# A change to a kernel

A Trainium2 kernel in raw Bass. Each change is traced through the code before it is run; then its result is given, and at the end why.

## The inputs

From the reference program:

~~~python
kernel_name = 'mk_cond_seq_d4_seqx_r8_38a781'
~~~

The reference program's inputs, by name, type and shape:

~~~text
x: float32 [32, 128, 144]
cond_1152: float32 [32, 144]
L0_cond_w_adaln: float32 [144, 864]
L0_cond_b_adaln: float32 [864]
L0_cond_w_qkv: float32 [144, 432]
L0_cond_b_qkv: float32 [432]
L0_cond_w_proj: float32 [144, 144]
L0_cond_b_proj: float32 [144]
L0_cond_w_gate: float32 [144, 4]
L0_cond_w1: float32 [4, 144, 576]
L0_cond_b1: float32 [4, 576]
L0_cond_w2: float32 [4, 576, 144]
L0_cond_b2: float32 [4, 144]
L1_cond_W_qkv: float32 [144, 432]
L1_cond_b_qkv: float32 [432]
L1_cond_W_proj: float32 [144, 144]
L1_cond_b_proj: float32 [144]
L1_cond_W_fc1: float32 [144, 576]
L1_cond_b_fc1: float32 [576]
L1_cond_W_fc2: float32 [576, 144]
L1_cond_b_fc2: float32 [144]
L1_cond_W_ada: float32 [144, 864]
L1_cond_b_ada: float32 [864]
L2_cond_g1: float32 [1]
L2_cond_g2: float32 [1]
L2_cond_qkv_w: float32 [432, 144]
L2_cond_qkv_b: float32 [432]
L2_cond_qg: float32 [1]
L2_cond_kg: float32 [1]
L2_cond_proj_w: float32 [144, 144]
L2_cond_proj_b: float32 [144]
L2_cond_fc1_w: float32 [576, 144]
L2_cond_fc1_b: float32 [576]
L2_cond_fc2_w: float32 [144, 576]
L2_cond_fc2_b: float32 [144]
L2_cond_ada_w: float32 [864, 144]
L2_cond_ada_b: float32 [864]
L3_cond_qkv_w: float32 [144, 432]
L3_cond_qkv_b: float32 [432]
L3_cond_proj_w: float32 [144, 144]
L3_cond_proj_b: float32 [144]
L3_cond_fc1_w: float32 [144, 576]
L3_cond_fc1_b: float32 [576]
L3_cond_fc2_w: float32 [576, 144]
L3_cond_fc2_b: float32 [144]
L3_cond_ada_w: float32 [144, 864]
L3_cond_ada_b: float32 [864]
~~~

## The kernel

This version passes the check below. Parts that the changes do not touch are left out, as marked.

~~~python
import math
from contextlib import ExitStack
from functools import partial
import concourse.bass as bass
from concourse import mybir
F32 = mybir.dt.float32
F32R = mybir.dt.float32r
BF16 = mybir.dt.bfloat16
I32 = mybir.dt.int32
ALU = mybir.AluOpType
ACT = mybir.ActivationFunctionType
AX = mybir.AxisListType
B, T, C = 32, 128, 144
H, D = 16, 9
HID = 576
E = 4
L = 4
G = 4
NG = B // G
TG = G * T
CM = 128
CR_CH = C - CM
REM = 4 * CR_CH + 2
# ... lines 24 to 26 left out
TB = T // H
TOK_V = [96, 48]
MASK = -1e30
KT = HID // 128 + 1
TAIL = HID - 128 * (KT - 1)
PAD = 128 - TAIL
VS = D + 1
VW = H * VS + 32
CR = 64
# ... lines 36 to 39 left out
Y_OF = [E * 2, 2, 2, 2]
UNITS = 8
AHEAD = 5
# ... lines 43 to 56 left out
def turned_at(l, g):
    return 16 * l + 3 + g if g < 7 else None
# ... lines 59 to 63 left out
def prepared_mlp(l, g):
    m, nxt = 16 * l + 8, 16 * l + 16
# ... lines 66 to 74 stand in the diff
    l, which, g = k // 16, k % 16 // 8, k % 8
# ... lines 76 to 78 left out
def build(nc, io):
    ctx = ExitStack()
    with ctx:
        def sb(name, shape, dt=F32):
            return ctx.enter_context(nc.sbuf_tensor(name, shape, dt))
        def sem(name):
            return ctx.enter_context(nc.semaphore(name))
        X = sb("X", [T, B, C])
        ident = sb("ident", [128, 128])
        maskb = sb("maskb", [TB, 2, T], BF16)
        identb = sb("identb", [128, 128], BF16)
        masks = sb("masks", [128, 2])
        gains = sb("gains", [128, 4])
        g12 = sb("g12", [128, 2])
        mhalf = sb("mhalf", [128, G])
        si = sb("si", [128, B])
        sir = sb("sir", [CR_CH + 1, B])
        wqkv = sb("wqkv", [CM, L, 3 * C])
        wproj = sb("wproj", [CM, L, C])
        wfc1_t = sb("wfc1", [CM, E * HID + PAD])
        wfc1 = wfc1_t[:, 0:E * HID].rearrange("p (e n) -> p e n", e=E)
        wfc2 = sb("wfc2", [128, E, KT, C])
        wgate = sb("wgate", [CM, E])
        rqkv = sb("rqkv", [REM, L, 3 * C], F32R)
        rproj = sb("rproj", [REM, L, C], F32R)
        rfc1_t = sb("rfc1", [REM, E * HID + PAD], F32R)
        rfc1 = rfc1_t[:, 0:E * HID].rearrange("p (e n) -> p e n", e=E)
        rgate = sb("rgate", [REM - 2, E], F32R)
        modm = sb("modm", [CM, L, 4, B])
        modr = sb("modr", [REM - 2, L, 4, B])
# ... lines 109 to 117 left out
        hr = sb("hr", [REM, 3, TG], F32R)
        parts = sb("parts", [QK_ROWS, 3, 3, TG], BF16)
# ... lines 120 to 122 left out
        negm = sb("negm", [T, G, 2, 64], BF16)
        mT = sb("mT", [128, G, T], BF16)
        pick = sb("pick", [128, 8, T], BF16)
        prob = sb("prob", [T, 4, 512])
        V = sb("V", [T, 3, G, VW])
        OT = sb("OT", [128, 2, 4, T])
# ... lines 129 to 133 left out
        onr = sb("onr", [REM, TG], F32R)
# ... lines 135 to 146 left out
        prob_f = prob[:].rearrange("p a n -> p (a n)")
        hid_f = hid[:].rearrange("p k t -> p (k t)")
        def by_token(n):
# ... lines 150 to 167 stand in the diff
        bank = [ctx.enter_context(nc.psum_tensor(f"bank{i}", [128, 512], F32)) for i in range(8)]
        qk_scr = nc.dram_tensor("qk_scr", [2, 2, 3, D, H, TG], BF16, kind="Internal").ap()
# ... lines 170 to 181 stand in the diff
        q_g = [sem("q_g0"), sem("q_g1")]
        s_ada, s_ht, s_hr, s_qk, s_qt = sem("s_ada"), sem("s_ht"), sem("s_hr"), sem("s_qk"), sem("s_qt")
        s_v, s_sm, s_mt, s_st, s_pv = sem("s_v"), sem("s_sm"), sem("s_mt"), sem("s_st"), sem("s_pv")
        s_otok, s_ont, s_onr, s_pj = sem("s_otok"), sem("s_ont"), sem("s_onr"), sem("s_pj")
        s_fc1, s_y, s_lg, s_vt = sem("s_fc1"), sem("s_y"), sem("s_lg"), sem("s_vt")
        a_si, a_gt, a_ht, a_p1, a_qt = sem("a_si"), sem("a_gt"), sem("a_ht"), sem("a_p1"), sem("a_qt")
        a_sq, a_exp, a_v, a_ot, a_ont = sem("a_sq"), sem("a_exp"), sem("a_v"), sem("a_ot"), sem("a_ont")
        a_gelu, a_ha, a_oa, a_vt = sem("a_gelu"), sem("a_ha"), sem("a_oa"), sem("a_vt")
        d_set, d_wa, d_ws, d_mod, d_stat = sem("d_set"), sem("d_wa"), sem("d_ws"), sem("d_mod"), sem("d_stat")
        d_mv, d_hm, d_hr, d_rep = sem("d_mv"), sem("d_hm"), sem("d_hr"), sem("d_rep")
        d_r1, d_sm, d_mt, d_rec = sem("d_r1"), sem("d_sm"), sem("d_mt"), sem("d_rec")
        d_on, d_onr, d_gate, d_ss = sem("d_on"), sem("d_onr"), sem("d_gate"), sem("d_ss")
        d_nw, d_qn, d_top, d_cw, d_y = sem("d_nw"), sem("d_qn"), sem("d_top"), sem("d_cw"), sem("d_y")
# ... lines 195 to 200 stand in the diff
            chunks += [("qkv", l), ("proj", l)]
        NEAR = 2
        EARLY = len(chunks)
# ... lines 204 to 208 left out
        def staged(i):
            return i % NST if i < EARLY else i - EARLY
# ... lines 211 to 219 left out
        y_base = [8 * sum(Y_OF[:l]) for l in range(L + 1)]
        def operand(l, side, n, U, s, i):
# ... lines 222 to 226 left out
            at = (G * c + b) * TG
# ... lines 228 to 273 stand in the diff
                sp.dma_start(wfc1[:, at, :], w1[0:CM, :]).then_inc(done, 16)
                sp.dma_start(wfc2[:, at, 0:KT - 1, :], w2[0:128 * (KT - 1), :].rearrange("(k p) c -> p k c", p=128)) \
# ... lines 276 to 294 stand in the diff
                sp.dma_start(gbuf[:, i1 % 2, :, :].rearrange("t b c -> t (b c)"),
                             gate_scr[l, w, G * g:G * g + G, :].rearrange("b c -> (b c)").unsqueeze(0)
                             .to_broadcast([T, G * C])).then_inc(q_g[i1 % 2], 16)
            def write_parts(l, n):
# ... lines 299 to 302 left out
                for m in range(3):
# ... lines 304 to 306 left out
                    for side in range(2):
# ... lines 308 to 313 left out
                        if l < 3:
                            sp.dma_start(qk_scr[p, side, :, a:b].rearrange("a d h t -> (d h) a t"), src).then_inc(q_w, 16)
                            continue
                        for part in range(3):
                            sp.dma_start(tok_scr[p, side, :, :, part, a:b].rearrange("c b d h w -> (d h) (c b) w"),
# ... lines 319 to 328 stand in the diff
                    sp.wait_ge(s_v, CR + 2 * 26)
# ... lines 330 to 352 left out
            def masks_in():
                sp.wait_ge(s_st, CR + 16 * 24)
                sp.wait_ge(s_sm, CR + 16 * 24)
                for r in range(3):
                    for s in range(2):
                        for side in range(2):
                            row = 64 * s + KS
                            sp.dma_start(qk[row:row + TB, side, r].rearrange("r h t -> r (h t)")
                                         .rearrange("r (x t) -> r x t", t=T),
                                         maskb[:, side, :].unsqueeze(1).to_broadcast([TB, 8 * G, T])) \
                                .then_inc(q_mask, 16)
# ... lines 364 to 374 stand in the diff
                for g in range(8):
                    if g < 6:
                        write_parts(l, n0 + g + 2)
                        read_parts(l, n0 + g + 2)
# ... lines 379 to 389 stand in the diff
                    masks_in()
                for g in range(8):
# ... lines 392 to 401 left out
                    if l == 3:
# ... lines 403 to 409 stand in the diff
            sp.wait_ge(q_out, 16 * NG)
# ... lines 411 to 437 stand in the diff
                for b in range(G):
                    mm = pe.transpose(bank[o][:, T * b:T * b + T], xn[:, i % 2, b, 0:CM], ident[:])
                mm.then_inc(s_ht, 1)
# ... lines 441 to 450 left out
            def q_and_k(l, n, m, o):
                out = bank[o][0:QK_ROWS, :]
                if l == 2:
                    pe.wait_ge(d_qn, CR + 8 * (n - 16) + (8 if m else 4))
                    qs, _ = by_token(n)
                    for b in range(G):
                        mm = pe.transpose(out[:, T * b:T * b + T], qs[:, b, QK_ROWS * m:QK_ROWS * m + QK_ROWS], ident[:])
                    mm.then_inc(s_qk, 1)
                    return
                k = 16 * l + n % 8
                cols = slice(QK_ROWS * m, QK_ROWS * m + QK_ROWS)
                wait_normed(k)
                h, r = hT[:, slot_of(k), :], hr[:, slot_of(k), :]
                if l == 3:
                    h, r = (x.rearrange("c (b i y z) -> c y b i z", b=G, i=TB, y=4) for x in (h, r))
                pe.matmul(out, wqkv[:, l, cols], h, start=True, stop=False)
                pe.matmul(out, rqkv[:, l, cols], r, start=False, stop=True).then_inc(s_qk, 1)
# ... lines 468 to 497 left out
            def scores_for_max(l, U):
                n = U // UNITS
                pe.wait_ge(d_sm, CR + 2 * U)
                if U % UNITS == 0:
                    for s in range(2):
                        pe.wait_ge(q_r[n % 3][s], fetched(n))
                for i in range(4):
                    for s in range(2):
                        mm = pe.matmul(bank[s][:, T * i:T * i + T], operand(l, 0, n, U, s, i),
                                       operand(l, 1, n, U, s, i), start=True, stop=True)
                        if i == 3:
                            mm.then_inc(s_sm, 1)
# ... lines 510 to 550 left out
            def on_rem(n, o):
                pe.wait_ge(g_ox, CR + n + 1)
                for b in range(G):
# ... lines 554 to 559 stand in the diff
                    out, at = bank[o][:, C * (b % 2):C * (b % 2) + C], slice(T * b, T * b + T)
                    pe.matmul(out, OnT[:, at], wproj[:, l, :], start=True, stop=False)
                    mm = pe.matmul(out, onr[:, at], rproj[:, l, :], start=False, stop=True)
# ... lines 563 to 605 stand in the diff
                    pe.wait_ge(d_hm, CR + 4 * (NTH[m0 + 2] + 1))
                start_layer(l)
                for g in range(8):
                    n, m = n0 + g, m0 + g
                    new = turned_at(l, g)
                    for u in range(UNITS):
                        U = UNITS * n + u
# ... lines 613 to 728 left out
            def mlp(l):
# ... lines 730 to 832 left out
                def after_seq(g, b):
# ... lines 834 to 837 left out
                    if l == 1 and g in (4, 6):
                        n = N + (g - 4) // 2
                        o = 7 - b % 2
                        if b == 0:
                            pe.wait_ge(d_hm, CR + 4 * (NTH[first_of] + 1))
                        elif b == 1:
                            pe.wait_ge(a_ht, CR + 4 * (NTH[first_of] + 1))
# ... lines 845 to 850 stand in the diff
# ... lines 851 to 859 left out
                for g in range(8):
# ... lines 861 to 864 left out
                    for e in range(E if l == 0 else 1):
                        f0 = fc1_base[l] + FC1_OF[l] * g + KT * e
                        for t in range(KT):
                            first(e, f0, h, (t,))
                            if e == 0:
# ... lines 870 to 876 stand in the diff
                            project(l, N - 1, 1, 7)
                if l == 1:
                    pe.wait_ge(d_hm, CR + 4 * (NTH[M + 2] + 1))
# ... lines 880 to 882 left out
                    for b in range(G):
                        if b < 2:
                            pe.wait_ge(d_r1, CR + 3 * (N + 1) + 2 + b)
# ... lines 886 to 895 stand in the diff
        @block.scalar
        def _(act):
# ... lines 898 to 900 left out
# ... lines 901 to 906 stand in the diff
                                   scale=modm[:, l, 2 * w + 1, at:at + 1], bias=modm[:, l, 2 * w, at:at + 1]) \
                        .then_inc(a_ht, 1)
# ... lines 909 to 962 left out
            def out_rem(n, o):
                act.wait_ge(s_onr, CR + n + 1)
                act.wait_ge(d_onr, CR + n)
                act.activation(ohi[:], bank[o][0:REM - 2, :], ACT.Copy).then_inc(a_oa, 1)
# ... lines 967 to 986 stand in the diff
                    n, m = n0 + g, m0 + g
                    new = turned_at(l, g)
                    q0 = 2 if l == 2 else 0
                    for u in range(UNITS):
                        U = UNITS * n + u
# ... lines 992 to 1018 left out
            def mlp(l):
# ... lines 1020 to 1068 left out
                if l == 1:
                    part1(N + 1, 1, 7)
                    part1(N + 1, 2, 6)
# ... lines 1072 to 1093 stand in the diff
                n = WIDTH[what]
                rows = REM - 2 if what == "gate" else REM
                if i < EARLY:
                    dve.wait_ge(q_st[i % NST],
                                sum((16 if chunks[x][0] == "gate" else 32) for x in range(i % NST, i + 1, NST)))
                else:
                    dve.wait_ge(q_late[i - EARLY], 32)
                st = stage[0:rows, staged(i), 0:n]
                out = rgate[:] if what == "gate" else SPLIT[what][:, slot(what, k), :]
                dve.wait_ge(d_ws, CR + (i if i < EARLY else i + 1))
                dve.tensor_copy(wtmp[0:rows, 0:n], st).then_inc(d_wa, 1)
                dve.wait_ge(d_wa, CR + i + 1)
                dve.scalar_tensor_tensor(out, wtmp[0:rows, 0:n].bitcast(F32), masks[0:rows, 1:2], st,
                                         ALU.mult, ALU.add).then_inc(d_ws, 1)
# ... lines 1108 to 1110 left out
            def stats(k, seqs=range(G)):
                i, g = NTH[k], k % 8
                if k >= 8:
                    dve.wait_ge(g_x, CR + 2 * (k - 7))
                dve.wait_ge(d_mv, CR + 4 * i)
                for b in seqs:
                    dve.bn_stats(stat[:, b, :], X[:, G * g + b, :]).then_inc(d_stat, 1)
                if i >= 2:
                    dve.wait_ge(*normal(ORDER[i - 2]))
                for b in seqs:
                    dve.wait_ge(d_stat, CR + 4 * i + b + 1)
                    dve.bn_aggr(mv[:, i % 2, b, :], stat[:, b, :]).then_inc(d_mv, 1)
            def normalise(k):
                i, l, g = NTH[k], k // 16, k % 8
                p = i % 2
                dve.wait_ge(g_rs, CR + i + 1)
                dve.wait_ge(d_mv, CR + 4 * (i + 1))
                dve.wait_ge(s_hr, CR + i - 1)
                dve.wait_ge(s_ht, CR + i - 1)
                for b in range(G):
                    x = X[:, G * g + b, :]
                    if l == 2:
                        dve.tensor_scalar(xn[:, p, b, :], x, rstd[:, p, b:b + 1], None, ALU.mult).then_inc(d_xn, 1)
                    else:
                        dve.tensor_scalar(xn[:, p, b, :], x, mv[:, p, b, 0:1], rstd[:, p, b:b + 1],
                                          ALU.subtract, ALU.mult).then_inc(d_xn, 1)
# ... lines 1137 to 1193 left out
            def head_max(l, U, s):
                n, u = U // UNITS, U % UNITS
                b = u // 2
                dve.wait_ge(s_sm, CR + 2 * U + s + 1)
                if u % 2 == 0 and s == 0:
                    dve.wait_ge(s_mt, CR + U // 2 - 3)
                dve.tensor_reduce(negm[:, b, s, 4 * (u % 2):4 * (u % 2) + 4],
                                  bank[s][:].rearrange("q (h k) -> q h k", k=T),
                                  AX.X, ALU.max, negate=True).then_inc(d_sm, 1)
# ... lines 1203 to 1228 left out
                return bank[o][:, 0:2 * C].rearrange("t (b c) -> t b c", b=2)
# ... lines 1230 to 1255 stand in the diff
                    n, m = n0 + g, m0 + g
                    new = turned_at(l, g)
                    nxt = turned_at(l, g + 1) if g < 6 else 16 * l + 8 + g - 4
                    q0 = 2 if l == 2 else 0
                    for u in range(UNITS):
                        U = UNITS * n + u
# ... lines 1262 to 1324 left out
            def mlp(l):
                m0, N = 16 * l + 8, 8 * l + 8
                def experts(g, e, q):
# ... lines 1328 to 1331 left out
                    for b in (2 * q, 2 * q + 1):
                        y = bank[4 + q][:, C * (b % 2):C * (b % 2) + C]
                        w = cw[:, b, e:e + 1]
                        if e == 0:
                            ins = dve.tensor_scalar(acc[:, b, :], y, w, None, ALU.mult)
# ... lines 1337 to 1342 stand in the diff
                        normed(4 * N - 1)
# ... lines 1344 to 1370 left out
                    if g == 0:
                        for q in range(2):
                            dve.wait_ge(s_pj, CR + 2 * N - 1 + q)
# ... lines 1374 to 1382 stand in the diff
                        gated(i1, q, acc[:, 2 * q:2 * q + 2, :] if l == 0 else pair_of(4 + q))
                if l == 1:
                    rest1(N + 1, 1, 7)
# ... lines 1386 to 1432 stand in the diff
            for l in range(1, L):
# ... lines 1434 to 1436 left out
        def _(pool):
            for x in (g_zero, g_set, g_ra, g_rb, g_rc, g_rd, g_rs, g_xn, g_xr, g_p2, g_p3, g_x, g_ew, g_ox):
                pool.sem_inc(x, CR)
            def prepare(k):
                factor(k)
                rows(k)
                copies(k)
# ... lines 1444 to 1479 left out
            def copies(k):
                i = NTH[k]
                p = i % 2
                pool.wait_ge(*normal(k))
                pool.wait_ge(s_hr, CR + i - 1)
                pool.tensor_copy(xr[:, p], xn[:, p, :, CM:C].unsqueeze(2).to_broadcast([T, G, 4, CR_CH])).then_inc(g_xr, 1)
# ... lines 1486 to 1496 left out
            def add_to_x(i1):
                g = i1 % 8
                for q in range(2):
                    pool.wait_ge(d_gate, CR + 2 * i1 + q + 1)
                    x = X[:, G * g + 2 * q:G * g + 2 * q + 2, :]
                    pool.tensor_tensor(x, x, gx[:, q, :, :], ALU.add).then_inc(g_x, 1)
# ... lines 1503 to 1514 stand in the diff
                    prepare(3)
# ... lines 1516 to 1561 left out
            pool.wait_ge(g_zero, CR + 1)
# ... lines 1563 to 1569 stand in the diff
class Inputs:
    pass
def kernel(**inputs):
# ... lines 1573 to 1577 left out
    def put(name, a):
        a = np.ascontiguousarray(a)
        arrays["in_" + name] = a
        return nc.dram_tensor("in_" + name, list(a.shape), F32, kind="ExternalInput").ap()
# ... lines 1582 to 1584 left out
    io = Inputs()
    io.x = given("x")
    io.cT = given("cond_1152", turned=True)
    io.ident = put("ident", np.eye(128, dtype=np.float32))
    masks = np.zeros((128, 2), np.float32)
    masks[CR_CH:2 * CR_CH, 0] = masks[3 * CR_CH:4 * CR_CH, 0] = -1.0
    masks[2 * CR_CH:4 * CR_CH, 1] = masks[REM - 1, 1] = -1.0
    io.masks = put("masks", masks)
    own = np.arange(T)[None, :] // 4 % TB == np.arange(TB)[:, None]
    io.block_mask = put("block_mask", np.stack([np.where(own, 0.0, MASK), own], axis=1).astype(np.float32))
    io.gains = [given("L2_cond_" + x) for x in ("g1", "g2", "qg", "kg")]
    ada = [("L0_cond_w_adaln", "L0_cond_b_adaln"), ("L1_cond_W_ada", "L1_cond_b_ada"),
           ("L2_cond_ada_w", "L2_cond_ada_b"), ("L3_cond_ada_w", "L3_cond_ada_b")]
# ... lines 1598 to 1616 left out
    ada, qkv, proj = pairs(ada, 2), qkv_pairs(qkv), pairs(proj, 2)
# ... lines 1618 to 1622 left out
    io.ada_w, io.ada_b = [w for w, _ in ada], [b for _, b in ada]
    io.qkv_w, io.proj_w = [w for w, _ in qkv], [w for w, _ in proj]
    io.gate_w = given("L0_cond_w_gate")
    def rest(what, k):
        if what == "gate":
            return io.gate_w[CM:C, :], None
        w, b = {"qkv": qkv, "proj": proj, "fc1": fc1}[what][k]
        return w[CM:C, :], b
    io.rest = rest
    io.mlp = lambda k: (fc1[k][0], fc2[k][0], fc2[k][1])
    io.out = nc.dram_tensor("out", [B, T, C], F32, kind="ExternalOutput").ap()
# ... lines 1634 to 1636 left out
~~~

## The check

Each version is built for the chip and then run in the instruction-level simulator with its race detector on. The run must end, and the outputs must be finite and agree with the reference within bounds. A version can fail by a data race, a semaphore race, a deadlock, NaN or inf, wrong values, a read of memory that it has not written, or a refusal by the build. The simulator fills memory that was never written with NaN and refuses most reads of bytes that still belong to an earlier tile.

## Change 1, to the kernel above

~~~diff
--- before.py
+++ after.py
@@ -66,9 +66,9 @@
     if l == L - 1:
         return {1: [m + 4], 2: [m + 5], 3: [m + 6], 4: [m + 7]}.get(g, [])
     return {0: [], 1: [m + 4], 2: [nxt], 3: [m + 5], 4: [m + 6, nxt + 1], 5: [m + 7], 6: [nxt + 2], 7: [nxt + 3]}[g]
-BY_POOL = [k for l in range(L) for k in ([0, 1, 2, 3] if l == 0 else []) + [turned_at(l, g) for g in range(1, 7)]
+BY_POOL = [k for l in range(L) for k in ([3] if l == 0 else []) + [turned_at(l, g) for g in range(1, 7)]
            + [16 * l + 10, 16 * l + 11]]
-BY_DVE = [k for l in range(L) for g in range(8) for k in prepared_mlp(l, g)]
+BY_DVE = [0, 1, 2] + [k for l in range(L) for g in range(8) for k in prepared_mlp(l, g)]
 NTH_POOL = {k: i for i, k in enumerate(BY_POOL)}
 NTH_DVE = {k: i for i, k in enumerate(BY_DVE)}
 def slot_of(k):
@@ -150,18 +150,21 @@
             room = prob_f if n < 18 else hid_f
             return (room[:, 0:G * 2 * C].rearrange("t (b n) -> t b n", b=G),
                     room[:, G * 2 * C:(G + 2) * 2 * C].rearrange("t (b n) -> t b n", b=2))
-        maskf = prob_f[0:TB, 0:2 * T].rearrange("p (a t) -> p a t", a=2)
+        wfc2_f = wfc2[:].rearrange("p e k c -> p (e k c)")
+        maskf = wfc2_f[0:TB, L * C:L * C + 2 * T].rearrange("p (a t) -> p a t", a=2)
+        gsb = wfc2_f[0:2 * B, 0:L * C].rearrange("b (l n) -> b l n", l=L)
         vt = [wfc1[0:TOK_V[0], E - 1, 0:TG], wfc2[0:TOK_V[1], E - 1].rearrange("p k c -> p (k c)")[:, 0:TG]]
         rt = wfc2[:, E - 1].rearrange("p k c -> p (k c)")[:, TG:TG + G * 2 * H].rearrange("t (b h) -> t b h", b=G)
         def turned_v(n):
             room = qk[0:G * D, n - 24, 2].rearrange("p h t -> p (h t)").bitcast(F32) if n < 26 else hid_f[0:G * D]
             return room[:, 0:H * T]
-        gsb = parts[0:B].rearrange("p m a t -> p (m a t)").bitcast(F32)[:, 0:L * 2 * C].rearrange("b (l n) -> b l n", l=L)
         qk_f = qk[:].rearrange("p a r h t -> p (a r h t)").bitcast(F32)
-        ada = qk_f[:, 0:L * 6 * C].rearrange("p (l n) -> p l n", l=L)
-        adar = qk_f[0:CR_CH + 1, L * 6 * C:2 * L * 6 * C].rearrange("p (l n) -> p l n", l=L)
-        ada4 = qk_f[:, 2 * L * 6 * C:2 * L * 6 * C + 2 * 2 * 4 * 4 * CR_CH] \
-            .rearrange("p (a k n) -> p a k n", a=4, k=4)
+        at1, at2 = 4 * TG, 16 * TG
+        ada = qk_f[:, at1:at1 + L * 6 * C].rearrange("p (l n) -> p l n", l=L)
+        adar = qk_f[0:CR_CH + 1, at2:at2 + L * 6 * C].rearrange("p (l n) -> p l n", l=L)
+        mods_m = qk_f[0:2 * B, at1 + L * 6 * C:at1 + L * 6 * C + 2 * CM].rearrange("b (s c) -> b s c", s=2)
+        mods_r = qk_f[0:2 * B, at2 + L * 6 * C:at2 + L * 6 * C + 2 * (REM - 2)] \
+            .rearrange("b (s k c) -> b s k c", s=2, c=CR_CH)
         NST = 3
         wtmp = hid_f[0:REM, NST * HID:NST * HID + HID].bitcast(F32R)
         stage = hid_f[0:REM, 0:NST * HID].rearrange("p (s n) -> p s n", s=NST)
@@ -170,12 +173,14 @@
         tok_scr = nc.dram_tensor("tok_scr", [2, 2, 4, G, 3, D, H, 32], BF16, kind="Internal").ap()
         v_scr = nc.dram_tensor("v_scr", [2, 4, G, D, H, 32], F32, kind="Internal").ap()
         gate_scr = nc.dram_tensor("gate_scr", [L, 2, B, C], F32, kind="Internal").ap()
-        q_c, q_x0, q_x1, q_w0 = sem("q_c"), sem("q_x0"), sem("q_x1"), sem("q_w0")
+        q_si, q_id, q_c, q_w0 = sem("q_si"), sem("q_id"), sem("q_c"), sem("q_w0")
+        q_wp = sem("q_wp")
+        q_x, q_x3 = [sem(f"q_x{i}") for i in range(3)], sem("q_x3")
         q_ada = [sem(f"q_ada{l}") for l in range(L)]
         q_w1 = sem("q_w1")
         q_st = [sem(f"q_st{i}") for i in range(NST)]
         q_late, q_w2 = [sem(f"q_late{i}") for i in range(L - 1)], sem("q_w2")
-        q_gs, q_out = sem("q_gs"), sem("q_out")
+        q_gs, q_out = [sem(f"q_gs{l}") for l in range(L)], sem("q_out")
         q_w = sem("q_w")
         q_r = [[sem(f"q_r{r}{s}") for s in range(2)] for r in range(3)]
         q_vw, q_vr, q_mask = sem("q_vw"), sem("q_vr"), sem("q_mask")
@@ -195,6 +200,7 @@
         g_zero, g_set, g_ra, g_rb, g_rc = sem("g_zero"), sem("g_set"), sem("g_ra"), sem("g_rb"), sem("g_rc")
         g_rd, g_rs, g_xn, g_xr, g_p2, g_p3 = sem("g_rd"), sem("g_rs"), sem("g_xn"), sem("g_xr"), sem("g_p2"), sem("g_p3")
         g_x, g_ew, g_ox, d_xn = sem("g_x"), sem("g_ew"), sem("g_ox"), sem("d_xn")
+        s_mod, d_ms = sem("s_mod"), sem("d_ms")
         block = ctx.enter_context(nc.Block())
         chunks = [("qkv", 0), ("proj", 0), ("gate", 0)] + [("fc1", L - 1 + e) for e in range(E)]
         for l in range(1, L):
@@ -228,46 +234,35 @@
             return tile.rearrange("r h t -> r (h t)")[:, at + i:at + TG:4]
         @block.sync
         def _(sp):
-            def load_chunk(i):
+            def load_chunk(i, q=sp):
                 what, k = chunks[i]
                 n = WIDTH[what]
                 done = q_st[i % NST] if i < EARLY else q_late[i - EARLY]
                 if NST <= i < EARLY:
                     sp.wait_ge(d_ws, CR + i - NST + 1)
                 src, bias = io.rest(what, k)
-                sp.dma_start(stage[0:4 * CR_CH, staged(i), 0:n], src.unsqueeze(0).to_broadcast([4, CR_CH, n])) \
+                q.dma_start(stage[0:4 * CR_CH, staged(i), 0:n], src.unsqueeze(0).to_broadcast([4, CR_CH, n])) \
                     .then_inc(done, 16)
                 if bias is not None:
-                    sp.dma_start(stage[4 * CR_CH:REM, staged(i), 0:n], bias.unsqueeze(0).to_broadcast([2, n])) \
+                    q.dma_start(stage[4 * CR_CH:REM, staged(i), 0:n], bias.unsqueeze(0).to_broadcast([2, n])) \
                         .then_inc(done, 16)
-            sp.dma_start(si[:], io.cT[0:CM]).then_inc(q_c, 16)
-            sp.wait_ge(d_set, CR + 1)
-            sp.dma_start(sir[0:CR_CH], io.cT[CM:C]).then_inc(q_c, 16)
-            sp.dma_start(ident[:], io.ident).then_inc(q_c, 16)
-            sp.dma_start(masks[:], io.masks).then_inc(q_c, 16)
-            sp.dma_start(maskf, io.block_mask).then_inc(q_c, 16)
-            for i, a in enumerate(io.gains):
-                sp.dma_start(gains[:, i:i + 1], a.unsqueeze(0).to_broadcast([128, 1])).then_inc(q_c, 16)
-            sp.dma_start(ada[:, 0, :], io.ada_w[0][0:CM, :]).then_inc(q_ada[0], 16)
-            sp.dma_start(adar[0:CR_CH, 0, :], io.ada_w[0][CM:C, :]).then_inc(q_ada[0], 16)
-            sp.dma_start(adar[CR_CH:CR_CH + 1, 0, :], io.ada_b[0].unsqueeze(0)).then_inc(q_ada[0], 16)
-            xv = io.x.rearrange("b t c -> t b c")
-            sp.dma_start(X[:, 0:2 * G, :], xv[:, 0:2 * G, :]).then_inc(q_x0, 16)
-            sp.dma_start(wqkv[:, 0, :], io.qkv_w[0][0:CM, :]).then_inc(q_w0, 16)
-            sp.dma_start(wproj[:, 0, :], io.proj_w[0][0:CM, :]).then_inc(q_w0, 16)
-            for i in range(NEAR):
-                load_chunk(i)
-            for l in range(1, L):
+            def load_ada(l):
                 sp.dma_start(ada[:, l, :], io.ada_w[l][0:CM, :]).then_inc(q_ada[l], 16)
                 sp.dma_start(adar[0:CR_CH, l, :], io.ada_w[l][CM:C, :]).then_inc(q_ada[l], 16)
                 sp.dma_start(adar[CR_CH:CR_CH + 1, l, :], io.ada_b[l].unsqueeze(0)).then_inc(q_ada[l], 16)
-            sp.dma_start(X[:, 2 * G:B, :], xv[:, 2 * G:B, :]).then_inc(q_x1, 16)
-            for l in range(L):
+            def save_gates(l):
                 sp.wait_ge(a_gt, CR + l + 1)
-                sp.dma_start(gate_scr[l].rearrange("w b c -> b w c"), gsb[:, l, :].rearrange("b (w c) -> b w c", w=2)) \
-                    .then_inc(q_gs, 16)
-            for i in range(NEAR, NST + NEAR):
-                load_chunk(i)
+                sp.dma_start(gate_scr[l].rearrange("w b c -> (w b) c"), gsb[:, l, :]).then_inc(q_gs[l], 16)
+            xv = io.x.rearrange("b t c -> t b c")
+            load_ada(0)
+            sp.dma_start(X[:, 0:G, :], xv[:, 0:G, :]).then_inc(q_x[0], 16)
+            load_chunk(0)
+            sp.dma_start(wqkv[:, 0, :], io.qkv_w[0][0:CM, :]).then_inc(q_w0, 16)
+            sp.dma_start(X[:, G:2 * G, :], xv[:, G:2 * G, :]).then_inc(q_x[1], 16)
+            load_ada(1)
+            sp.dma_start(X[:, 2 * G:3 * G, :], xv[:, 2 * G:3 * G, :]).then_inc(q_x[2], 16)
+            load_ada(2)
+            load_ada(3)
             def load_mlp(k, done):
                 w1, w2, b2 = io.mlp(k)
                 at = slot("fc1", k)
@@ -276,19 +271,21 @@
                     .then_inc(done, 16)
                 sp.dma_start(wfc2[0:TAIL, at, KT - 1, :], w2[128 * (KT - 1):HID, :]).then_inc(done, 16)
                 sp.dma_start(wfc2[TAIL:TAIL + 1, at, KT - 1, :], b2.unsqueeze(0)).then_inc(done, 16)
-            def far_weights():
-                for l in range(1, L):
-                    sp.dma_start(wqkv[:, l, :], io.qkv_w[l][0:CM, :]).then_inc(q_w1, 16)
-                    sp.dma_start(wproj[:, l, :], io.proj_w[l][0:CM, :]).then_inc(q_w1, 16)
-                sp.dma_start(wgate[:], io.gate_w[0:CM, :]).then_inc(q_w1, 16)
-                for e in range(E):
-                    load_mlp(L - 1 + e, q_w1)
-            def late_weights():
-                sp.wait_ge(s_y, CR + y_base[1])
-                for i in range(EARLY, len(chunks)):
-                    load_chunk(i)
-                for l in range(1, L):
-                    load_mlp(l - 1, q_w2)
+            def far_weights(g):
+                if g < E:
+                    load_mlp(L - 1 + g, q_w1)
+                if 0 < g < L:
+                    sp.dma_start(wqkv[:, g, :], io.qkv_w[g][0:CM, :]).then_inc(q_w1, 16)
+                    sp.dma_start(wproj[:, g, :], io.proj_w[g][0:CM, :]).then_inc(q_w1, 16)
+                if g == 0:
+                    sp.dma_start(wgate[:], io.gate_w[0:CM, :]).then_inc(q_w1, 16)
+            def late_weights(g):
+                if g == 0:
+                    sp.wait_ge(s_y, CR + y_base[1])
+                    for i in range(EARLY, len(chunks)):
+                        load_chunk(i)
+                if g % 2 and g // 2 < L - 1:
+                    load_mlp(g // 2, q_w2)
             def load_gates(i1):
                 l, w, g = i1 // 16, i1 % 16 // 8, i1 % 8
                 sp.wait_ge(d_gate, CR + 2 * i1 - 2)
@@ -319,10 +316,10 @@
                                          src[:, part].rearrange("r (a w) -> r a w", w=32)).then_inc(q_w, 16)
             def read_parts(l, n):
                 p, r = n % 2, n % 3
-                if n < 3:
+                if 1 <= n < 3:
                     sp.wait_ge(d_mod, CR + L)
-                    sp.wait_ge(s_ada, CR + L)
-                else:
+                    sp.wait_ge(s_mod, CR + L)
+                if n >= 3:
                     sp.wait_ge(s_st, CR + 16 * (n - 2))
                     sp.wait_ge(s_sm, CR + 16 * (n - 2))
                 if n == 26:
@@ -364,11 +361,19 @@
             def attention(l):
                 n0, m0 = 8 * l, 16 * l
                 if l == 0:
-                    sp.wait_ge(q_gs, 16 * L)
+                    write_parts(0, 0)
+                    read_parts(0, 0)
+                    for i in range(L):
+                        save_gates(i)
+                    write_parts(0, 1)
+                    read_parts(0, 1)
+                    sp.wait_ge(q_gs[0], 16)
                     load_gates(0)
-                    for n in range(2):
-                        write_parts(0, n)
-                        read_parts(0, n)
+                    sp.dma_start(X[:, 3 * G:B, :], xv[:, 3 * G:B, :]).then_inc(q_x3, 16)
+                    for i in range(NEAR, NST + NEAR):
+                        load_chunk(i)
+                    for i in range(1, L):
+                        sp.wait_ge(q_gs[i], 16)
                 if l == 2:
                     write_parts(l, n0 + 1)
                     read_parts(l, n0 + 1)
@@ -379,11 +384,13 @@
                         if l == 3:
                             turn_values(n0 + g + 2)
                     load_gates(m0 + g + 1)
+                    if l == 0 and g < 5:
+                        far_weights(g)
                     if l == 0 and 1 <= g <= 4:
                         for i in range(3 + 2 * g, 5 + 2 * g):
                             load_chunk(i)
-                    if l == 1 and g == 0:
-                        late_weights()
+                    if l == 1:
+                        late_weights(g)
             def mlp(l):
                 m0, n = 16 * l + 8, 8 * l + 8
                 if l == 2:
@@ -403,7 +410,6 @@
                         sp.wait_ge(g_x, CR + 2 * (m0 + g + 1))
                         sp.dma_start(io.out.rearrange("b t c -> t b c")[:, G * g:G * g + G, :], X[:, G * g:G * g + G, :]) \
                             .then_inc(q_out, 16)
-            far_weights()
             for l in range(L):
                 attention(l)
                 mlp(l)
@@ -411,27 +417,28 @@
         @block.tensor
         def _(pe):
             for x in (s_ada, s_ht, s_hr, s_qk, s_qt, s_v, s_sm, s_mt, s_st, s_pv, s_otok, s_ont, s_onr, s_pj, s_fc1,
-                      s_y, s_lg, s_vt):
+                      s_y, s_lg, s_vt, s_mod):
                 pe.sem_inc(x, CR)
             def layer_mods(l):
                 pe.wait_ge(q_ada[l], 48)
-                pe.wait_ge(d_rep, CR + l + 1)
-                if l >= 2:
-                    pe.wait_ge(d_mod, CR + l - 1)
-                    pe.wait_ge(a_gt, CR + l - 1)
-                o = 3 * (l % 2)
-                for k, col in enumerate((0, C, 3 * C, 4 * C)):
-                    pe.matmul(bank[o][:, B * k:B * k + B], ada[:, l, col:col + CM], si[:], start=True, stop=False)
-                    pe.matmul(bank[o][:, B * k:B * k + B], adar[:, l, col:col + CM], sir[:], start=False, stop=True)
-                for k in range(4):
-                    out = bank[o + 1][0:REM - 2, B * k:B * k + B]
-                    pe.matmul(out, ada4[:, 2 * (l % 2), k, :], si[:], start=True, stop=False)
-                    pe.matmul(out, ada4[0:CR_CH + 1, 2 * (l % 2) + 1, k, :], sir[:], start=False, stop=True)
-                for k, col in enumerate((2 * C, 5 * C)):
-                    pe.matmul(bank[o + 2][0:B, C * k:C * k + C], si[:], ada[:, l, col:col + C], start=True, stop=False)
-                    mm = pe.matmul(bank[o + 2][0:B, C * k:C * k + C], sir[:], adar[:, l, col:col + C],
-                                   start=False, stop=True)
+                if l:
+                    pe.wait_ge(d_ms, CR + l)
+                    pe.wait_ge(a_gt, CR + l)
+                for w in range(2):
+                    out, cols = bank[7][B * w:B * w + B, 0:3 * C], slice(3 * C * w, 3 * C * w + 3 * C)
+                    pe.matmul(out, si[:], ada[:, l, cols], start=True, stop=False)
+                    mm = pe.matmul(out, sir[:], adar[:, l, cols], start=False, stop=True)
                 mm.then_inc(s_ada, 1)
+            def turn_mods(l):
+                pe.wait_ge(d_ms, CR + l + 1)
+                if l:
+                    pe.wait_ge(d_mod, CR + l)
+                for s in range(2):
+                    pe.transpose(bank[4][:, 2 * B * s:2 * B * s + 2 * B], mods_m[:, s, :], ident[0:2 * B, 0:2 * B])
+                for s in range(2):
+                    mm = pe.transpose(bank[4][0:REM - 2, 2 * B * (s + 2):2 * B * (s + 3)],
+                                      mods_r[:, s].rearrange("b k c -> b (k c)"), ident[0:2 * B, 0:2 * B])
+                mm.then_inc(s_mod, 1)
             def t_main(k, o):
                 i = NTH[k]
                 pe.wait_ge(*normal(k))
@@ -554,6 +561,9 @@
                     mm = pe.transpose(bank[o][0:REM - 2, T * b:T * b + T], Onr[:, b].rearrange("t r c -> t (r c)"), ident[:])
                 mm.then_inc(s_onr, 1)
             def project(l, n, q, o):
+                if n == 0:
+                    pe.wait_ge(q_wp, 16)
+                    pe.wait_ge(d_ws, CR + NEAR)
                 pe.wait_ge(a_ont, CR + n + 1)
                 pe.wait_ge(d_onr, CR + n + 1)
                 for b in (2 * q, 2 * q + 1):
@@ -563,43 +573,50 @@
                 mm.then_inc(s_pj, 1)
             def start_layer(l):
                 U0 = 64 * l
-                if l == 1:
-                    pe.wait_ge(d_top, CR + 2 * 8)
-                if l == 3:
-                    pe.wait_ge(q_mask, 16 * 12)
                 for i in range(AHEAD):
-                    scores_for_max(l, U0 + i)
+                    if l in (0, 2):
+                        scores_for_max(l, U0 + i)
                     if i in (2, 4):
                         turn_max((U0 + i) // 2 - 1)
                 scores(l, U0)
             def attention(l):
                 n0, m0, last = 8 * l, 16 * l, 64 * l + 64
                 if l == 0:
-                    pe.wait_ge(q_w0, 32)
-                    pe.wait_ge(d_ws, CR + NEAR)
-                    pe.wait_ge(d_mod, CR + L)
-                    pe.wait_ge(a_gt, CR + L)
+                    layer_mods(0)
+                    turn_mods(0)
                     t_rem(0, 5)
                     t_main(0, 6)
-                    q_and_k(l, 0, 0, 0)
-                    q_and_k(l, 0, 1, 1)
-                    q_and_k(l, 0, 2, 2)
-                    pe.wait_ge(d_hm, CR + 4)
+                    pe.wait_ge(q_w0, 16)
+                    pe.wait_ge(d_ws, CR + 1)
+                    pe.wait_ge(d_set, CR + 2)
+                    for m in range(3):
+                        q_and_k(l, 0, m, m)
+                    layer_mods(1)
                     t_rem(1, 5)
                     t_main(1, 6)
+                    pe.wait_ge(d_mod, CR + 1)
                     values(l, 0, 0, 3)
                     values(l, 0, 1, 4)
-                    pe.wait_ge(d_r1, CR + 3)
                     for m in range(3):
+                        pe.wait_ge(d_r1, CR + m + 1)
                         q_and_k(l, 1, m, m)
+                    pe.wait_ge(a_v, CR + 2)
+                    turn_mods(1)
+                    layer_mods(2)
                     pe.wait_ge(d_hm, CR + 8)
                     t_rem(2, 5)
+                    pe.wait_ge(a_ht, CR + 8)
                     t_main(2, 6)
-                    pe.wait_ge(a_v, CR + 2)
+                    turn_mods(2)
+                    layer_mods(3)
+                    turn_mods(3)
+                    pe.wait_ge(d_mod, CR + 4)
                     values(l, 1, 0, 3)
                     values(l, 1, 1, 4)
                     pe.wait_ge(d_r1, CR + 6)
                     pe.wait_ge(a_v, CR + 4)
+                    pe.wait_ge(a_gt, CR + L)
+                    pe.wait_ge(d_set, CR + 3)
                 elif l == 2:
                     pe.wait_ge(a_qt, CR + 4 * 3)
                 else:
@@ -845,6 +862,14 @@
                         else:
                             pe.wait_ge(a_qt, CR + 4 * (n - 16) + b - 1)
                         q_and_k_by_token(n, b, o)
+                    if l in (0, 2) and g == 7:
+                        if b == 0 and l == 0:
+                            pe.wait_ge(d_top, CR + 2 * 8)
+                        if b == 0 and l == 2:
+                            pe.wait_ge(q_mask, 16 * 12)
+                        scores_for_max(l + 1, UNITS * N + b)
+                        if b == 3:
+                            scores_for_max(l + 1, UNITS * N + 4)
                     if l == 1 and g in (5, 7) and b == 3:
                         pe.wait_ge(a_ht, CR + 4 * (NTH[M + (g - 3) // 2] + 1))
                         q_and_k(2, N + (g - 5) // 2, 0, 6)
@@ -870,7 +895,7 @@
                                 after_tile(g, t)
                         for b in range(G):
                             second(e, g, f0, b)
-                            if e == 0:
+                            if e == (E - 1 if l == 0 and g == 7 else 0):
                                 after_seq(g, b)
                         if g == 0 and e == 0:
                             project(l, N - 1, 0, 6)
@@ -886,10 +911,8 @@
                         else:
                             pe.wait_ge(a_qt, CR + 4 * (N + 2 - 16) + b - 1)
                         q_and_k_by_token(N + 2, b, 7 - b % 2)
-            pe.wait_ge(q_c, 16 * 9)
             pe.wait_ge(a_si, CR + 2)
-            for l in range(L):
-                layer_mods(l)
+            pe.wait_ge(q_id, 16 * 2)
             for l in range(L):
                 attention(l)
                 mlp(l)
@@ -901,6 +924,8 @@
             def mod_main(k, o, seqs=range(G)):
                 l, w, g = k // 16, k % 16 // 8, k % 8
                 act.wait_ge(s_ht, CR + NTH[k] + 1)
+                if k == 0:
+                    act.wait_ge(d_mod, CR + 1)
                 for b in seqs:
                     at = G * g + b
                     act.activation(hT[:, slot_of(k), T * b:T * b + T], bank[o][:, T * b:T * b + T], ACT.Identity,
@@ -967,20 +992,25 @@
             def attention(l):
                 n0, m0, last = 8 * l, 16 * l, 64 * l + 64
                 if l == 0:
+                    gates(0)
                     mod_main(0, 6)
                     round_rem(0)
                     for m in range(3):
                         part1(0, m, m)
+                    gates(1)
                     mod_main(1, 6)
                     round_rem(1)
                     values_out(0, 0, 0, 3)
                     values_out(0, 0, 1, 4)
                     for m in range(3):
                         part1(1, m, m)
+                    gates(2)
                     mod_main(2, 6)
                     round_rem(2)
+                    gates(3)
                     values_out(0, 1, 0, 3)
                     values_out(0, 1, 1, 4)
+                    act.wait_ge(d_mod, CR + L)
                 for s in range(2):
                     weights(l, 64 * l, s)
                 for g in range(8):
@@ -1072,22 +1102,32 @@
                     act.wait_ge(s_y, CR + y_base[2])
                     for b in range(G):
                         head_squares(N + 2, b, 7 - b % 2)
-            act.wait_ge(q_c, 16 * 9)
+            def gates(l):
+                act.wait_ge(s_ada, CR + l + 1)
+                act.activation(gsb[:, l, :], bank[7][0:2 * B, 2 * C:3 * C], ACT.Tanh if l == 2 else ACT.Copy) \
+                    .then_inc(a_gt, 1)
+            act.dma_start(si[:], io.cT[0:CM]).then_inc(q_si, 16)
+            act.dma_start(ident[:], io.ident).then_inc(q_id, 16)
+            act.wait_ge(d_set, CR + 1)
+            act.dma_start(sir[0:CR_CH], io.cT[CM:C]).then_inc(q_si, 16)
+            act.dma_start(masks[:], io.masks).then_inc(q_id, 16)
+            act.wait_ge(q_si, 16 * 2)
             act.activation(si[:], si[:], ACT.Silu).then_inc(a_si, 1)
             act.activation(sir[0:CR_CH], sir[0:CR_CH], ACT.Silu).then_inc(a_si, 1)
-            for l in range(L):
-                act.wait_ge(s_ada, CR + l + 1)
-                act.activation(gsb[:, l, :], bank[3 * (l % 2) + 2][0:B, 0:2 * C], ACT.Tanh if l == 2 else ACT.Copy) \
-                    .then_inc(a_gt, 1)
-            act.wait_ge(d_mod, CR + L)
-            act.wait_ge(q_gs, 16 * L)
+            src, bias = io.rest(*chunks[1])
+            act.dma_start(stage[0:4 * CR_CH, 1, 0:C], src.unsqueeze(0).to_broadcast([4, CR_CH, C])).then_inc(q_st[1], 16)
+            act.dma_start(stage[4 * CR_CH:REM, 1, 0:C], bias.unsqueeze(0).to_broadcast([2, C])).then_inc(q_st[1], 16)
+            act.dma_start(wproj[:, 0, :], io.proj_w[0][0:CM, :]).then_inc(q_wp, 16)
+            act.dma_start(maskf, io.block_mask).then_inc(q_c, 16)
+            for i, a in enumerate(io.gains):
+                act.dma_start(gains[:, i:i + 1], a.unsqueeze(0).to_broadcast([128, 1])).then_inc(q_c, 16)
             for l in range(L):
                 attention(l)
                 mlp(l)
         @block.vector
         def _(dve):
             for x in (d_set, d_wa, d_ws, d_mod, d_stat, d_mv, d_hm, d_hr, d_r1, d_sm, d_mt, d_rec, d_on, d_onr, d_gate,
-                      d_ss, d_nw, d_qn, d_top, d_cw, d_y, d_rep, d_xn):
+                      d_ss, d_nw, d_qn, d_top, d_cw, d_y, d_rep, d_xn, d_ms):
                 dve.sem_inc(x, CR)
             def split_chunk(i):
                 what, k = chunks[i]
@@ -1230,26 +1270,45 @@
             def attention(l):
                 n0, m0, last = 8 * l, 16 * l, 64 * l + 64
                 if l == 0:
+                    dve.wait_ge(q_x[0], 16)
                     stats(0)
+                    mods_out(0)
+                    dve.wait_ge(q_id, 16 * 2)
+                    split_chunk(0)
+                    normalise(0)
+                    take_mods(0)
+                    dve.wait_ge(q_x[1], 16)
                     stats(1)
                     mod_rem(0, 5)
                     split_rem(0)
-                    stats(2)
+                    normalise(1)
                     for m in range(3):
                         rest1(0, m, m)
+                    mods_out(1)
                     mod_rem(1, 5)
                     split_rem(1)
+                    dve.wait_ge(q_x[2], 16)
+                    stats(2)
+                    normalise(2)
                     for m in range(3):
                         rest1(1, m, m)
+                    take_mods(1)
+                    mods_out(2)
                     mod_rem(2, 5)
                     split_rem(2)
-                    dve.wait_ge(q_x1, 16)
+                    take_mods(2)
+                    mods_out(3)
+                    set_up()
+                    take_mods(3)
+                    split_chunk(1)
+                    dve.wait_ge(q_x3, 16)
                     stats(3)
                 if l == 1:
                     dve.wait_ge(d_gate, CR + 2 * m0)
                 for U in range(64 * l, 64 * l + AHEAD):
-                    for s in range(2):
-                        head_max(l, U, s)
+                    if l in (0, 2):
+                        for s in range(2):
+                            head_max(l, U, s)
                     if U % 2 == 0 and U > 64 * l:
                         max_out(U // 2 - 1)
                 for g in range(8):
@@ -1337,6 +1396,10 @@
                         else:
                             ins = dve.scalar_tensor_tensor(acc[:, b, :], y, w, acc[:, b, :], ALU.mult, ALU.add)
                     ins.then_inc(d_y, 1)
+                def first_maxima():
+                    for U in range(UNITS * N, UNITS * N + AHEAD):
+                        for s in range(2):
+                            head_max(l + 1, U, s)
                 for g in range(8):
                     i1 = m0 + g
                     if g == 0:
@@ -1374,9 +1437,13 @@
                             gated(m0 - 1, q, pair_of(6 + q))
                     if l == 0:
                         for e in range(1, E):
+                            if g == 7 and e == E - 1:
+                                first_maxima()
                             for q in range(2):
                                 experts(g, e, q)
                         dve.wait_ge(d_y, CR + Y_OF[0] * (g + 1))
+                    if l == 2 and g == 7:
+                        first_maxima()
                     for q in range(2):
                         if l:
                             dve.wait_ge(s_y, CR + y_base[l] + 2 * g + q + 1)
@@ -1386,47 +1453,36 @@
                     rest1(N + 1, 2, 6)
                     head_sums(N + 2)
                     head_factors(N + 2)
-            def replicate(l):
-                dve.wait_ge(q_ada[l], 48)
-                dve.wait_ge(s_ada, CR + l - 1)
-                for a, src in ((0, ada[:, l, :]), (1, adar[:, l, :])):
-                    rows = src.shape[0]
-                    src = src.rearrange("p (w s c) -> p w s c", w=2, s=3)
-                    for w in range(2):
-                        out = ada4[0:rows, 2 * (l % 2) + a, 2 * w:2 * w + 2, :].rearrange("p s (r c) -> p s r c", r=4)
-                        ins = dve.tensor_copy(out, src[:, w, 0:2, CM:C].unsqueeze(2).to_broadcast([rows, 2, 4, CR_CH]))
-                ins.then_inc(d_rep, 1)
+            def mods_out(l):
+                dve.wait_ge(s_ada, CR + l + 1)
+                if l:
+                    dve.wait_ge(s_mod, CR + l)
+                src = bank[7][0:2 * B, 0:2 * C].rearrange("b (s c) -> b s c", s=2)
+                dve.tensor_copy(mods_m, src[:, :, 0:CM])
+                dve.tensor_copy(mods_r, src[:, :, CM:C].unsqueeze(2).to_broadcast([2 * B, 2, 4, CR_CH])).then_inc(d_ms, 1)
             def take_mods(l):
-                o = 3 * (l % 2)
-                dve.wait_ge(s_ada, CR + l + 1)
-                for out, src in ((modm[:, l], bank[o][:, 0:4 * B]), (modr[:, l], bank[o + 1][0:REM - 2, 0:4 * B])):
+                dve.wait_ge(s_mod, CR + l + 1)
+                for out, src in ((modm[:, l], bank[4][:, 0:4 * B]), (modr[:, l], bank[4][0:REM - 2, 4 * B:8 * B])):
                     out = out.rearrange("c (w s) b -> c w s b", s=2)
-                    src = src.rearrange("c (w s b) -> c w s b", s=2, b=B)
+                    src = src.rearrange("c (s w b) -> c w s b", s=2, b=B)
                     dve.tensor_copy(out[:, :, 0, :], src[:, :, 0, :])
                     ins = dve.tensor_scalar(out[:, :, 1, :], src[:, :, 1, :], 1.0, None, ALU.add)
                 ins.then_inc(d_mod, 1)
+            def set_up():
+                dve.tensor_copy(identb[:], ident[:])
+                for r in (0, 64):
+                    dve.tensor_copy(pick[r:r + 64], ident[r:r + 64, r:r + 8].unsqueeze(2).to_broadcast([64, 8, T]))
+                dve.memset(negm[:], 0.0)
+                dve.memset(onr[REM - 2:REM].bitcast(F32), 1.0)
+                dve.memset(wfc1_t[:, E * HID:E * HID + PAD], 0.0)
+                dve.memset(rfc1_t[:, E * HID:E * HID + PAD].bitcast(F32), 0.0)
+                dve.wait_ge(q_c, 16 * 5)
+                dve.tensor_copy(maskb[:], maskf)
+                dve.tensor_scalar(g12[:], gains[:, 0:2], float(C) ** 0.5, None, ALU.mult).then_inc(d_set, 1)
+                dve.wait_ge(d_set, CR + 3)
+            dve.memset(mhalf[:], -0.5)
             dve.memset(sir[:], 1.0).then_inc(d_set, 1)
-            dve.memset(mhalf[:], -0.5)
-            dve.memset(wfc1_t[:, E * HID:E * HID + PAD], 0.0)
-            dve.memset(rfc1_t[:, E * HID:E * HID + PAD].bitcast(F32), 0.0)
-            dve.memset(hr[REM - 2:REM].bitcast(F32), 1.0)
-            dve.memset(onr[REM - 2:REM].bitcast(F32), 1.0)
-            dve.wait_ge(q_c, 16 * 9)
-            dve.tensor_copy(identb[:], ident[:])
-            for r in (0, 64):
-                dve.tensor_copy(pick[r:r + 64], ident[r:r + 64, r:r + 8].unsqueeze(2).to_broadcast([64, 8, T]))
-            dve.memset(negm[:], 0.0)
-            dve.tensor_copy(maskb[:], maskf)
-            dve.tensor_scalar(g12[:], gains[:, 0:2], float(C) ** 0.5, None, ALU.mult).then_inc(d_set, 1)
-            replicate(0)
-            for i in range(NEAR):
-                split_chunk(i)
-            for l in range(L):
-                if l + 1 < L:
-                    replicate(l + 1)
-                take_mods(l)
-            dve.wait_ge(d_mod, CR + L)
-            dve.wait_ge(q_x0, 16)
+            dve.memset(hr[REM - 2:REM].bitcast(F32), 1.0).then_inc(d_set, 1)
             attention(0)
             ones_row(EARLY)
             mlp(0)
@@ -1503,12 +1559,14 @@
             def attention(l):
                 n0, m0 = 8 * l, 16 * l
                 if l == 0:
-                    prepare(0)
-                    prepare(1)
+                    for k in range(2):
+                        factor(k)
+                        copies(k)
                     pool.wait_ge(g_xr, CR + 2)
                     for m in range(3):
                         parts23(0, m)
-                    prepare(2)
+                    factor(2)
+                    copies(2)
                     pool.wait_ge(g_xr, CR + 3)
                     for m in range(3):
                         parts23(1, m)
@@ -1563,7 +1621,7 @@
             ones = V[:].rearrange("t p b v -> t (p b) v")[:, :, 0:H * VS].rearrange("t a (h e) -> t a h e", e=VS)
             pool.memset(ones[:, :, :, D], 1.0).then_inc(g_set, 1)
             pool.wait_ge(g_set, CR + 1)
-            pool.wait_ge(d_set, CR + 2)
+            pool.wait_ge(d_set, CR + 1)
             for l in range(L):
                 attention(l)
                 mlp(l)
~~~

### Trace

1. Inventory, in diff order.
- `BY_POOL`/`BY_DVE`: groups 0, 1, 2 move to Vector.
- `maskf` and `gsb` move into `wfc2`. `ada`/`adar` move to `at1`, `at2` inside `qk`, with `mods_m`, `mods_r` behind them.
- New semaphores: `q_si`, `q_id`, `q_wp`, `q_x[]`, `q_x3`, `q_gs[l]`, `s_mod`, `d_ms`.
- SP: loads reordered, `save_gates`, `far_weights(g)`, `late_weights(g)`, and the `n < 3` wait narrowed.
- PE: `layer_mods` writes bank 7, `turn_mods` bank 4; `project` has new waits; the layer 0 prologue is re-interleaved; five `scores_for_max` move into `mlp` for l = 0, 2; `after_seq` is deferred at l = 0, g = 7.
- ACT: `gates(l)`, own DMAs, a `d_mod` wait in `mod_main(0)`.
- DVE: `mods_out`, new `take_mods`, `set_up`, `first_maxima`; `d_set` now has three increments.
- Pool: `factor` and `copies` without `rows`; `d_set` wait drops to CR + 1.

2. Does the new `ada` place collide with the early `read_parts(0, 0)`? `masks_in` shows `8 * G` blocks of T per (side, r), so each is 8·TG bf16 = 4·TG = 2048 fp32. r = 0 lies at 0..2048 and 6144..8192. `ada` plus `mods_m` covers 2048..5760; `adar` plus `mods_r` covers 8192..11776, below 12288. Both stay in r = 1, 2. Reads for n = 1, 2 wait `d_mod` CR + 4 and `s_mod` CR + 4, after the last matmul and transpose. Clear.

3. Are `gsb` (64 rows, columns 0..576) and `maskf` (8 rows, 576..832) overwritten by `far_weights`? SP waits every `q_gs[i]` first. For `maskf`, `load_chunk(4)` waits `d_ws` CR + 2, made by `split_chunk(1)`, which follows `set_up` and its `wait_ge(d_set, CR + 3)`. That chain closes it.

4. Layout. For w = 0, 1, bank 7 rows 32w..32w+31 receive shift, scale, gate in columns 0..431 (1728 bytes, under 2 KiB). The two groups use separate quadrants, so neither start clears the other's bits. `gates` takes 288..431 of 64 rows and stores it as `(w b) c`, the wanted order. The transposes put s at 64s and 128 + 64s; `take_mods` reads `(s w b)` and writes index 2w + s, as `mod_main` consumes it. Values agree.

5. Counts. `sir` gives `d_set` 1, `hr` 2, `g12` 3. ACT needs 1, PE waits 2 before the first QKV and 3 before the scores. `mhalf` precedes `sir` on the in-order Vector queue, so the Pool wait for 1 covers it. `q_c` has one mask and four gains: 80, as waited. `q_si` 32, `q_id` 32. `q_st[1]` gets 32 from ACT, and chunk 4 joins it only after `d_ws` CR + 2.

6. Removed wait on `d_mod` before `mod_rem(0, 5)`: is `modr` ready? `stats(1)` stands between, with a wait on its own `bn_stats` completions, which are later on the same strict FIFO. Later layers have many such waits. It closes.

7. Bank 4: `turn_mods(0)`, `take_mods(0)`, then `values(0, 0, 1, 4)` behind `d_mod` CR + 1; `turn_mods(1)` behind `a_v` CR + 2; `values(1, …)` behind `d_mod` CR + 4. Bank 7 as a write target: `layer_mods(l)` waits both `d_ms` and `a_gt` CR + l, so writing after reading is ordered.

8. Are the two readers of bank 7 ordered with each other? ACT runs `act.wait_ge(s_ada, CR + l + 1)`, then reads `bank[7][0:2 * B, 2 * C:3 * C]`. DVE runs `dve.wait_ge(s_ada, CR + l + 1)`, for l > 0 also `s_mod` CR + l, then reads `bank[7][0:2 * B, 0:2 * C]` twice. Neither waits for the other's `a_gt` or `d_ms`. First trip: both may leave on `s_ada` CR + 1, if `stats(0)` is finished. Middle trip, l = 1: DVE arrives after `rest1(0, …)`, ACT after `part1(0, …)`, and both can be held by PE's `layer_mods(1)`. Last trip, l = 3: `s_ada` CR + 4 frees both again. The columns are disjoint but the bank and quadrants 0 and 1 are the same. The Trainium skill's PSUM page counts ACT read against DVE read on one bank × quadrant as a collision, different columns included, with wrong data. The removed code had kept `gsb`'s source in bank o + 2, apart from the DVE sources o and o + 1. No printed line closes this.

9. Does the prologue deadlock? PE `layer_mods(2)` needs `d_ms` CR + 2, from `mods_out(1)`, which needs `s_ada` CR + 2 and `s_mod` CR + 1, both earlier. DVE `normalise(2)` needs Pool `factor(2)`, which sits behind `parts23(0, m)`, fed by `rest1(0, m)`, already issued. `turn_mods(2)` needs `mods_out(2)`, which needs `s_ada` CR + 3, earlier on PE. SP's `save_gates(3)` waits for ACT `gates(3)`, which needs nothing from `write_parts(0, 1)`. No cycle in the printed lines.

10. Moved maxima: U = 64..68 at l = 0, g = 7, from b = 0..3 plus one, equals AHEAD. DVE finishes `experts(7, 2, q)` first, then five pairs of `head_max`, then `experts(7, 3, q)`. `s_mt` is needed at up to CR + 31 and layer 0 gives 32. PE's `d_top` CR + 16 guards the logits. At l = 2, `masks_in` runs before SP's loop and waits `s_sm` CR + 384, reached by U = 191. Whether other deferred work inside `after_seq` at g = 7 has consumers ahead of it is in left-out lines.

11. Bank 5 and `t_rem(1, 5)`: the removed `d_hm` wait is presumably covered by `wait_normed(0)` in `q_and_k`, whose body is left out. `t_rem(2, 5)` keeps `d_hm` CR + 8 and `t_main(2, 6)` gains `a_ht` CR + 8.

12. Weighing: the aliasing, counts and prologue order hold. What remains open is step 8, met at the start of the kernel: two engines released by one semaphore onto one PSUM bank. Whether the check counts two reads as a conflict decides much. The forecast is a bank conflict among the unordered accesses, with substantial doubt.

Verdict before the run: it fails with a data race (chance of passing: 47 in 100).

### Result

The version failed with a data race.

~~~text
PsumBankConflict: PSUM bank conflict (core 0): Activation READ(bank7) and the earlier DVE READ(bank7) both use PSUM bank 7, partitions 0-31, and nothing orders them: the earlier instruction is DVE instruction #13 and engine Activation is only synchronized with DVE instructions through #2.
Prior Instruction I-22243 : DVE TensorCopy out=[dt.float32@qk_set+11648:[[12288, 64], [1, 128]]] in=[dt.float32@bank7_set+128:[[512, 64], [144, 2], [0, 4], [1, 16]]]  update:S[d_ms]++1
Current Instruction I-17928 : ACT Activation wait:S[s_ada]>=65 out=[dt.float32@wfc2_set:[[2880, 64], [1, 144]]] in=[dt.float32@bank7_set+288:[[512, 64], [1, 144]], 0, 1, 0] func=ActivationFunctionType.Copy  update:S[a_gt]++1
~~~

## Trying a fix

Step 8 found this fault. The message names its first trip: `gates(0)` (`s_ada` >= 65, bank 7 from column 288) against the `mods_r` copy of `mods_out(0)` (from column 128), with Activation synchronized only through DVE #2. `gates` must also wait for that copy's `d_ms` increment.

~~~diff
--- before.py
+++ after.py
@@ -1105,4 +1105,5 @@
             def gates(l):
                 act.wait_ge(s_ada, CR + l + 1)
+                act.wait_ge(d_ms, CR + l + 1)
                 act.activation(gsb[:, l, :], bank[7][0:2 * B, 2 * C:3 * C], ACT.Tanh if l == 2 else ACT.Copy) \
                     .then_inc(a_gt, 1)
~~~

`d_ms` CR + l + 1 follows both copies of `mods_out(l)`, and `layer_mods(l + 1)` still waits for both readers, so all four trips are ordered. No printed DVE instruction ahead of `mods_out(l)` needs ACT work behind `gates(l)`, so no cycle appears. The next `d_ms` increment follows `a_gt`. The remaining risk is a hidden fault in the moved maxima on banks 0 and 1, or in left-out waits. A pass is likelier. Chance of passing: 74 in 100.

The patched version passed the check.

The run confirms that the added wait clears the conflict and that the prologue still ends; the patched version was not run on a chip. It is a cure. It gives up the overlap of the two readers, and for l > 0 `gates(l)` now inherits the `s_mod` CR + l wait of `mods_out(l)`. The kept `s_ada` wait is redundant beside it. The moved maxima were not tested alone.

## Why change 1 failed

The deciding rule is that two engines may not access one PSUM bank and 32-partition quadrant at once, two reads and disjoint columns included. The simulator enforces it, and the Trainium skill's PSUM page states it for ScalarE read against VectorE read. Before the change the gates lay in `bank[o + 2]`, apart from `bank[o]` and `bank[o + 1]`, which `take_mods` read.

On a chip, overlapping reads raise `PSUM_COLLISION` and mostly return wrong data, by the same page. Whether these two overlap in a given run depends on when `stats(0)` ends; not run.

The trace in hindsight. Step 8 decided it: it set the two `s_ada` waits side by side and saw the shared bank 7 with its quadrants 0 and 1. The result settles the doubt of step 12, whether two reads count as a conflict: they do. The pass of the patched version also bears out, in the simulator, the closings of steps 2, 3, 9 and 10, since only one wait was added. Step 11 rested on a guess about the left-out body of `wait_normed`, and step 10 left part of `after_seq` open; the pass shows no fault there, but it does not prove what the left-out lines hold.

To carry over. When a change packs results that lay in separate PSUM banks into one bank, check that any two accesses by different engines to the same 32-partition quadrant of that bank are ordered, the later one behind the earlier one directly or through a chain of waits. A shared wait for the producer does not order two readers, even if they read disjoint columns.
